# A change to a kernel

A Trainium2 kernel in raw Bass. Each change is traced through the code before it is run; then its result is given, and at the end why.

## The inputs

From the reference program:

~~~python
kernel_name = 'mk_gnn_ffn_d2_gnn_r32_7d6529'
~~~

The reference program's inputs, by name, type and shape:

~~~text
x: float32 [512, 512]
src: int32 [16384]
dst: int32 [16384]
edge_attr_16: float32 [16384, 16]
edge_weight: float32 [16384]
L0_gnn_Wq: float32 [512, 512]
L0_gnn_bq: float32 [512]
L0_gnn_Wk: float32 [512, 512]
L0_gnn_bk: float32 [512]
L0_gnn_Wv: float32 [512, 512]
L0_gnn_bv: float32 [512]
L0_gnn_Wo: float32 [512, 512]
L0_gnn_bo: float32 [512]
L0_gnn_We: float32 [16, 8]
L0_gnn_be: float32 [8]
L0_ffn_router_w: float32 [512, 8]
L0_ffn_router_b: float32 [8]
L0_ffn_gate_up_proj: float32 [8, 512, 2048]
L0_ffn_gate_up_proj_bias: float32 [8, 2048]
L0_ffn_down_proj: float32 [8, 1024, 512]
L0_ffn_down_proj_bias: float32 [8, 512]
L1_gnn_ln_gamma: float32 [512]
L1_gnn_ln_beta: float32 [512]
L1_gnn_cheb_W: float32 [5, 512, 512]
L1_gnn_cheb_b: float32 [512]
L1_gnn_lin_W: float32 [512, 512]
L1_gnn_lin_b: float32 [512]
L1_ffn_Wr: float32 [8, 512]
L1_ffn_br: float32 [8]
L1_ffn_W1: float32 [8, 512, 1024]
L1_ffn_b1: float32 [8, 1024]
L1_ffn_W2: float32 [8, 1024, 512]
L1_ffn_b2: float32 [8, 512]
~~~

## The kernel

This version passes the check below. Parts that the changes do not touch are left out, as marked.

~~~python
from contextlib import ExitStack
import concourse.bass as bass
from concourse import mybir
from concourse.alu_op_type import AluOpType as ALU
ACT = mybir.ActivationFunctionType
F32 = mybir.dt.float32
F16 = mybir.dt.float16
I32 = mybir.dt.int32
U32 = mybir.dt.uint32
AX_X = mybir.AxisListType.X
P = 128
X_SCALE = 16.0
W_SCALE = 256.0
XW_BACK = 1.0 / (X_SCALE * W_SCALE)
EDGE_SCALE = 4096.0
EB_SCALE = 64.0
LAP_SCALE = 64.0
# ... lines 18 to 23 stand in the diff
    def add(self, ins):
        self.k += 1
        ins.then_inc(self.sem, 1)
# ... lines 27 to 30 left out
def build_network(nc, a, out):
    N, D = a["x"].shape
    T = N // P
    K = D // P
    C = a["src"].shape[0] // P
    H = a["be"].shape[0]
    HD = D // H
    NG = 32
    GN = N // NG
    GP = P // GN
    NE = a["router_b"].shape[0]
    J = a["chunks0"].shape[1]
    W = 64
    S = 160
    TAIL = S - P
    MORE = 2 * N // (S + 1)
    PASSES = NE + MORE
    OFF = 256
    assert D == 512 and N == 512 and T == 4 and C % 8 == 0 and GN * H == P and J == 8 and NE == 8
    ctx = ExitStack()
    with ctx:
        def sb(name, shape, dt):
            return ctx.enter_context(nc.sbuf_tensor(name, shape, dt))
        def sem(name):
            return ctx.enter_context(nc.semaphore(name))
        KB = 256
        r_stage = sb("r_stage", [P, 24 * KB], F32)
        r_split = sb("r_split", [P, 48 * KB], F32)
        r_gnn = sb("r_gnn", [P, 48 * KB], F32)
        r_work = sb("r_work", [P, 28 * KB], F32)
        r_mid = sb("r_mid", [P, 16 * KB], F32)
        x_sb = sb("x_sb", [P, T, D], F32)
# ... lines 63 to 65 left out
        def view(region, start_kb, n, dt, pattern=None, **sizes):
            per = 2 if dt == F16 else 1
            ap = region[:, int(start_kb * KB):int(start_kb * KB) + n // per]
            if dt != F32:
                ap = ap.bitcast(dt)
            return ap.rearrange(pattern, **sizes) if pattern else ap
# ... lines 72 to 74 left out
        lap_hi = view(r_lap, 0, T * N, F16, "p (t n) -> p t n", t=T)
        lap_lo = view(r_lap, 4, T * N, F16, "p (t n) -> p t n", t=T)
        EC = P // 16
        attr = view(r_work, 0, C // EC * P, F32, "p (g e) -> p g e", e=P)
        xn = view(r_work, 16, T * D, F32, "p (t d) -> p t d", t=T)
# ... lines 80 to 84 left out
        qkvo_lo = [view(r_gnn, 8 * m + 4, K * D, F16, "p (k n) -> p k n", k=K) for m in range(4)]
        v_sb = view(r_mid, 0, T * D, F32, "p (t d) -> p t d", t=T)
        score = view(r_mid, 8, T * P, F32, "p (t h k) -> p t h k", t=T, h=H)
        iota_i = view(r_mid, 10, N, F32).bitcast(I32)
# ... lines 89 to 91 left out
        bv_bc = view(r_gnn, 40, D, F32)
        bo_bc = view(r_gnn, 42, D, F32)
# ... lines 94 to 102 left out
        src_hot = [view(r_work, 14 * b, GC * N, F16, "p (c n) -> p c n", c=GC) for b in range(2)]
        dst_hi = [view(r_work, 14 * b + 4, GC * N, F16, "p (c n) -> p c n", c=GC) for b in range(2)]
        dst_lo = [view(r_work, 14 * b + 8, GC * N, F16, "p (c n) -> p c n", c=GC) for b in range(2)]
        ebd = [view(r_work, 14 * b + 12, GC * 2 * P, F16, "p (c s q) -> p c s q", c=GC, s=2) for b in range(2)]
# ... lines 107 to 109 left out
        src_hot_n = [view(r_work, 7 * b, GC * N, F16, "p (c n) -> p c n", c=GC) for b in range(NB)]
        dst_n = [[view(r_work, 7 * b + 4 + 0.5 * s, GC * W, F16, "p (c n) -> p c n", c=GC) for s in range(2)]
                 for b in range(NB)]
        ebd_n = [view(r_work, 7 * b + 5, GC * 2 * P, F16, "p (c s q) -> p c s q", c=GC, s=2) for b in range(NB)]
        rel_hot = [view(r_lap, 4.5 + 0.5 * b, GC * W, F16, "p (c w) -> p c w", c=GC) for b in range(2)]
        GROUPS = ((0, 1), (1, 2), (2, T))
        prob = [view(r_work, t, H * 32, F32) for t in range(T)]
        probT = [view(r_work, 4 + t, H * 32, F32, "p (h n) -> p h n", h=H) for t in range(T)]
        oT_hi = [view(r_work, 8 + t, K * P, F16, "p (k n) -> p k n", k=K) for t in range(T)]
        oT_lo = [view(r_work, 12 + t, K * P, F16, "p (k n) -> p k n", k=K) for t in range(T)]
        share_of = view(r_work, 24, T * H * 2, F32, "p (t h g) -> p t h g", t=T, h=H)
        lap_f = [view(r_gnn, 2 * t, N, F32) for t in range(T)]
        gl_b = [view(r_work, 0.625 * b, S, F32) for b in range(2)]
        ac_b = [view(r_work, 1.25 + 0.625 * b, S, F32) for b in range(2)]
        ah_b = [view(r_work, 2.5 + 0.3125 * b, S, F16) for b in range(4)]
        al_b = [view(r_work, 3.75 + 0.3125 * b, S, F16) for b in range(4)]
        yT = view(r_work, 5, K * S, F32, "p (k s) -> p k s", k=K)
        xg_hi = [view(r_work, 8 + 8 * b, K * S, F16, "p (k s) -> p k s", k=K) for b in range(2)]
# ... lines 128 to 133 stand in the diff
        cheb_raw = {4: view(r_gnn, 8, K * D, F32, "p (k n) -> p k n", k=K),
                    3: view(r_gnn, 16, K * D, F32, "p (k n) -> p k n", k=K),
                    1: view(r_gnn, 40, K * D, F32, "p (k n) -> p k n", k=K),
                    2: view(r_split, 24, K * D, F32, "p (k n) -> p k n", k=K),
                    0: view(r_split, 32, K * D, F32, "p (k n) -> p k n", k=K),
                    5: view(r_split, 40, K * D, F32, "p (k n) -> p k n", k=K)}
        cheb_all = r_gnn[:, :].bitcast(F16)
        bk = [view(r_mid, 8 * b, T * D, F32, "p (t d) -> p t d", t=T) for b in range(2)]
        bk_hi = view(r_work, 0, T * D, F16, "p (t d) -> p t d", t=T)
        bk_lo = view(r_work, 4, T * D, F16, "p (t d) -> p t d", t=T)
        xT_f = [view(r_work, 2 * k, N, F32) for k in range(K)]
        out_t = [view(r_work, 16 + 2 * t, D, F32) for t in range(T)]
        iota_n = sb("iota_n", [P, N], F16)
# ... lines 147 to 162 left out
        stats = sb("stats", [P, T, 6], F32)
# ... lines 164 to 174 left out
        rows = [view(r_mid, 0.5 * i, P, F32) for i in range(2)]
        cb_bc = sb("cb_bc", [P, D], F32)
        lb_bc = sb("lb_bc", [P, D], F32)
# ... lines 178 to 183 left out
        bias_sel = [view(r_work, 24, MORE * cols_of[f] * NE, F32, "p (i c e) -> p i c e", i=MORE, c=cols_of[f])
                    for f in range(2)]
        b_out = [view(r_mid, 1 + 2 * f, D, F32)[0:NE, :] for f in range(2)]
# ... lines 187 to 215 left out
        combp = sb("combp", [P, T, PASSES + 2], F32)
        share = sb("share", [P, T, 2, PASSES + 2], F16)
# ... lines 218 to 223 stand in the diff
        list_f = sb("list_f", [1, 24], F32)
        list_i = [sb(f"list_i{f}", [1, 24], I32) for f in range(2)]
        x_dram = [nc.dram_tensor(f"x_dram{f}", [N + 1 + S, D], F32, kind="Internal").ap() for f in range(2)]
        pb = [ctx.enter_context(nc.psum_tensor(f"pb{i}", [P, 512], F32)) for i in range(8)]
# ... lines 228 to 276 left out
        laphi_ready = sem("laphi_ready")
        laplo_ready = sem("laplo_ready")
# ... lines 279 to 284 left out
        place_psum = sem("place_psum")
        list_ready = sem("list_ready")
# ... lines 287 to 293 stand in the diff
        moe_tables = sem("moe_tables")
        cheb_in = [sem(f"cheb_in{m}") for m in range(K + 2)]
# ... lines 296 to 302 left out
        out_done = sem("out_done")
        class Expert:
            def __init__(self, f):
                self.f = f
                self.parts = 2 - f
                self.chunk = self.parts * K * P + D
# ... lines 309 to 325 left out
                self.xghi = sem(f"{g}xghi_ready")
# ... lines 327 to 329 left out
                self.y_psum = sem(f"{g}y_psum")
                self.y_act = sem(f"{g}y_act")
                self.y_dve = sem(f"{g}y_dve")
                self.y_sent = sem(f"{g}y_sent")
                self.y_free = sem(f"{g}y_free")
# ... lines 335 to 351 left out
        ex = [Expert(f) for f in range(2)]
# ... lines 353 to 383 left out
        def _(sp):
            sp.dma_start(x_sb[:, :, :], a["x"].rearrange("(t p) d -> p t d", p=P)).then_inc(x_in, 16)
            for dst, name in ((src_i, "src"), (dst_i, "dst"), (w_f, "edge_weight")):
                sp.dma_start(dst, a[name].rearrange("(c p) -> c p", p=P)).then_inc(edges_in, 16)
            for m, name in enumerate(("Wq", "Wk", "Wv", "Wo")):
                sp.dma_start(w_raw[m].rearrange("p (k n) -> p k n", k=K),
                             a[name].rearrange("(k p) n -> p k n", p=P)).then_inc(wraw_in[m], 16)
                if m == 0:
                    sp.dma_start(attr, a["attr"]).then_inc(attr_in, 16)
                    sp.dma_start(we_b, a["WeB"]).then_inc(attr_in, 16)
            chunks = [a["chunks0"], a["chunks1"]]
            def load_chunk(x, e, w, c):
                if not (isinstance(e, int) and e == 0 and c < 4):
                    sp.wait_ge(x.whi, e * J + (c - 3))
                    sp.wait_ge(x.wlo, e * J + (c - 3))
                s = chunks[x.f].rearrange("e j p n -> p e j n")[:, bass.ds(w, 1), c:c + 1, :]
                sp.dma_start(x.stage(c), s.rearrange("p e j n -> p (e j n)")).then_inc(x.w_in[c % 4], 16)
            def load_matrix(m):
                sp.dma_start(cheb_raw[m], a["cheb_lin"][m].rearrange("(k p) n -> p k n", p=P)).then_inc(cheb_in[m], 16)
            def keep_x(f):
                rows = x_dram[f][1:N + 1, :].rearrange("(t p) d -> p t d", p=P)
                for t in range(T):
                    sp.dma_start(rows[:, t, :], x_sb[:, t, :]).then_inc(x_kept[f], 16)
                for s, n in enumerate((P, TAIL)):
                    o = N + 1 + s * P
                    sp.dma_start(x_dram[f][o:o + n, :], x_sb[0:n, 0, :]).then_inc(x_kept[f], 16)
            def more_experts(f):
                x = ex[f]
                n = count_more(f, sp)
                w = sp.value_load(list_i[f][0:1, 8:9], min_val=0, max_val=NE - 1)
                for c in range(AHEAD):
                    load_chunk(x, NE, w, c)
                def body(e, par):
                    w = sp.value_load(list_i[f][0:1, bass.ds(e - NE + 8, 1)], min_val=0, max_val=NE - 1)
                    for c in range(AHEAD, J):
                        load_chunk(x, e, w, c)
                    v = sp.value_load(list_i[f][0:1, bass.ds(e - NE + 9, 1)], min_val=0, max_val=NE - 1)
                    for c in range(AHEAD):
                        load_chunk(x, e + 1, v, c)
                further(sp, n, body)
                return n + (NE - 1)
            for c in range(J):
                load_chunk(ex[0], 0, 0, c)
            sp.wait_ge(x1_ready, T)
            keep_x(0)
            for c in range(J):
                load_chunk(ex[0], 1, 1, c)
            for m, e0, e1 in ((4, 2, 4), (3, 4, 6), (1, 6, NE)):
                load_matrix(m)
                with sp.Fori(e0, e1) as e:
# ... lines 434 to 443 stand in the diff
            for c in range(AHEAD):
                load_chunk(ex[1], 0, 0, c)
            load_matrix(0)
            load_matrix(5)
            for c in range(AHEAD, J):
                load_chunk(ex[1], 0, 0, c)
            sp.wait_ge(xn_ready, 4 * T)
            keep_x(1)
            with sp.Fori(1, NE) as e:
# ... lines 453 to 461 stand in the diff
            nc.gpsimd.memset(mask[:, :], 1.0).then_inc(iota_step, 1)
            nc.gpsimd.memset(zeros[:, :], 0.0).then_inc(tables, 1)
            nc.gpsimd.iota(iota_i, pattern=[[1, N]], base=0, channel_multiplier=0).then_inc(iota_step, 1)
# ... lines 465 to 472 left out
            nc.gpsimd.tensor_copy(iota_n[:, :], iota_i).then_inc(tables, 1)
# ... lines 474 to 491 left out
            nc.gpsimd.iota(spare_i[:, :], pattern=[[P, 2]], base=N + 1, channel_multiplier=1).then_inc(rank_step, 1)
# ... lines 493 to 499 left out
            nc.gpsimd.memset(slots[:, :, :, :], 0.0).then_inc(moe_tables, 1)
            def send_back(f, e):
                x = ex[f]
                pool.wait_ge(x.slots_ready, e + 1)
                nc.gpsimd.tensor_scalar(vacant[:, :], slots[:, e, :, 0], 0.0, None, ALU.is_equal)\
                    .then_inc(x.rows_ready, 1)
                pool.wait_ge(x.rows_ready, 4 * e + 1)
                nc.gpsimd.tensor_tensor(vacant[:, :], vacant[:, :], spare_row[:, :], ALU.mult).then_inc(x.rows_ready, 1)
                pool.wait_ge(x.rows_ready, 4 * e + 2)
                nc.gpsimd.tensor_tensor(vacant[:, :], vacant[:, :], slots[:, e, :, 0], ALU.add).then_inc(x.rows_ready, 1)
                pool.wait_ge(x.rows_ready, 4 * e + 3)
                nc.gpsimd.tensor_copy(rows_i[:, e, :], vacant[:, :]).then_inc(x.rows_ready, 1)
                pool.wait_ge(x.rows_ready, 4 * e + 4)
                pool.wait_ge(x.y_act, e + 1)
                pool.wait_ge(x.y_dve, e + 1)
                if e == 0:
                    pool.wait_ge(x_kept[f], x.x_store)
                pool.indirect_dma_start(x_dram[f], bass.IndirectOffsetOnAxis(ap=rows_i[:, e, 0:1], axis=0),
                                        y_sb[:, 0, :], None, compute_op=ALU.add).then_inc(x.y_sent, 16)
                pool.indirect_dma_start(x_dram[f], bass.IndirectOffsetOnAxis(ap=rows_i[0:TAIL, e, 1:2], axis=0),
                                        y_sb[0:TAIL, 1, :], None, compute_op=ALU.add).then_inc(x.y_sent, 16)
                pool.wait_ge(x.y_sent, 32 * (e + 1))
# ... lines 522 to 534 stand in the diff
            inv_sqrt(2)
            inv_sqrt(3)
            inv_sqrt(4)
            send_all(1)
        @block.scalar
        def _(act):
# ... lines 541 to 543 left out
            act.dma_start(rows[0][:, :], a["gate_up_bias"].rearrange("e (j p) -> (e j) p", p=P)).then_inc(small_in, 16)
            for name, r, n in rows1:
                s = a[name].rearrange("e (j p) -> (e j) p" if name == "b1" else "(j p) -> j p", p=P)
                act.dma_start(rows[1][r:r + n, :], s).then_inc(small_in, 16)
            for dst, name in ((bv_bc, "bv"), (bo_bc, "bo"), (be_bc, "be"), (rt_b[0][:, :], "router_b"), (rt_b[1][:, :], "br")):
                act.dma_start(dst, a[name].partition_broadcast(P)).then_inc(small_in, 16)
            for f, name in enumerate(("router_w", "WrT")):
                act.dma_start(rt_raw[f][:, :, :], a[name].rearrange("(k p) e -> p k e", p=P)).then_inc(small_in, 16)
            for f, name in enumerate(("down_bias", "b2")):
                act.dma_start(b_out[f], a[name]).then_inc(small_in, 16)
            def x_hi(n):
                for k in range(K):
                    act.wait_ge(xt_psum, K * n + k + 1)
                    nc.scalar.activation(xT_hi[:, k, :], pb[4 + k][:, :], ACT.Copy, scale=X_SCALE)\
                        .then_inc(xhi_ready, 1)
            def node_hi(f):
                act.wait_ge(xn_ready, T * (2 if f == 0 else 4))
                for t in range(T):
                    nc.scalar.activation(xn_hi[:, t, :], xn[:, t, :], ACT.Copy, scale=X_SCALE)\
                        .then_inc(xnhi_ready, 1)
            def weight_hi(x, e, c):
# ... lines 565 to 567 left out
                nc.scalar.activation(x.hi(c), x.stage(c), ACT.Copy, scale=W_SCALE).then_inc(x.whi, 1)
            def qkvo_hi_part(m):
                act.wait_ge(wraw_in[m], 16)
                nc.scalar.activation(qkvo_hi[m], w_raw[m].rearrange("p (k n) -> p k n", k=K), ACT.Copy,
                                     scale=W_SCALE).then_inc(qw_hi, 1)
            def qk_out(i):
                act.wait_ge(qk_psum, i + 1)
                dst, c = (qT, i) if i < K else (kT, i - K)
                nc.scalar.activation(dst[:, c, :], pb[(4 + i) % 8][:, :], ACT.Identity, bias=cols[:, i // K, c:c + 1],
                                     scale=XW_BACK).then_inc(qk_ready, 1)
# ... lines 578 to 590 left out
            for c in range(AHEAD):
                weight_hi(ex[0], 0, c)
            act.wait_ge(scatter_psum, 1)
            act.wait_ge(score_psum, T)
            def edge_sums(t):
                nc.scalar.activation(adj[:, t, :], pb[t][:, :], ACT.Copy, scale=1.0 / EDGE_SCALE,
# ... lines 597 to 601 left out
            def head_out(t):
                act.wait_ge(o_psum, 4 * (t + 1))
                nc.scalar.activation(oT_hi[t], pb[t][:, :].rearrange("p (k n) -> p k n", k=K), ACT.Copy,
                                     scale=X_SCALE).then_inc(ohi_ready, 1)
# ... lines 606 to 618 left out
            def act_hi(x, s, j, early):
# ... lines 620 to 622 left out
                nc.scalar.activation(ah_b[j % 4], ac_b[j % 2], ACT.Copy,
                                     scale=X_SCALE * XW_BACK if x.f == 0 else X_SCALE).then_inc(x.ahi, 1)
            def expert_step(x, e, j, par, first=False):
                b, s = j % 2, e * J + j
                if j == 3 and not first:
                    turn_in(x, e - 1)
                if first and x.f == 0 and j == 2:
                    act.wait_ge(lapf_ready, T)
# ... lines 631 to 636 stand in the diff
                        act.wait_ge(x.act, s - 1)
                    nc.scalar.activation(gl_b[b], x.hid_bank(0, b), ACT.Gelu_apprx_sigmoid,
                                         bias=at_expert(bias[0], e, j), scale=XW_BACK).then_inc(x.gate, 1)
                else:
                    if not (first and j < 2):
                        act.wait_ge(x.alo, s - 1)
                    nc.scalar.activation(ac_b[b], x.hid_bank(0, b), ACT.Gelu, bias=at_expert(bias[1], e, j),
# ... lines 644 to 653 stand in the diff
                    nc.scalar.activation(yT[:, d, :], out_bank(d), ACT.Identity,
                                         bias=at_expert(bias[x.f], p, x.out_col + d), scale=XW_BACK / SHARE)\
                        .then_inc(x.yt_act, 1)
            def weigh(x, p):
                act.wait_ge(x.y_psum, p + 1)
                act.wait_ge(x.slots_ready, p + 1)
                act.wait_ge(x.y_free, p + 1)
                nc.scalar.activation(y_sb[:, 0, :], pb[4][:, :], ACT.Identity, scale=at_slot(p, 0))\
                    .then_inc(x.y_act, 1)
            def gathered_hi(x, e, par):
                for i in range(2):
                    act.wait_ge(x.xg_psum, e * 4 + (i + 1))
                    nc.scalar.activation(xg_hi[par][:, 2 * i:2 * i + 2, :],
                                         pb[4 + i][:, :].rearrange("p (k n) -> p k n", k=2)[:, :, 0:S],
                                         ACT.Copy).then_inc(x.xghi, 1)
            def experts(f):
                x = ex[f]
# ... lines 671 to 684 left out
                act.wait_ge(more_ready, f + 1)
                further(act, n, body)
# ... lines 687 to 693 stand in the diff
                act.wait_ge(cheb_in[m], 16)
                if m in (2, 1):
                    act.wait_ge(cheb_lo, K * (4 - m))
                elif m == 0:
                    act.wait_ge(laplo_ready, T)
                elif m == K + 1:
                    act.wait_ge(cheb_lo, K * 4)
                for k in range(K):
                    nc.scalar.activation(cheb_at(m, k, 0), cheb_raw[m][:, k, :], ACT.Copy, scale=W_SCALE)\
                        .then_inc(cheb_hi, 1)
# ... lines 704 to 713 stand in the diff
                                     scale=cols[:, 2, k:k + 1]).then_inc(xf_ready, 1)
                act.wait_ge(xf_ready, k + 1)
                nc.scalar.activation(xT_hi[:, k, :], xT_f[k], ACT.Copy).then_inc(xhi_ready, 1)
            act.wait_ge(ex[0].down, last * J + J)
            for c in range(AHEAD):
                weight_hi(ex[1], 0, c)
            for i in range(4):
                for t in range(T):
# ... lines 722 to 724 left out
                    nc.scalar.activation(bk_hi[:, t, :], bk[i % 2][:, t, :], ACT.Copy,
                                         scale=B_SCALE if i < 3 else B_SCALE / 2).then_inc(bhi_ready, 1)
                cheb_part_hi(i + 2)
# ... lines 728 to 731 left out
            experts(1)
        @block.vector
# ... lines 734 to 740 stand in the diff
                for t in range(T - 1):
                    ch.add(V.bn_aggr(mv[:, t, :], stats[:, t, :]))
                ch.link(V.bn_aggr(mv[:, T - 1, :], stats[:, T - 1, :]))
                V.tensor_scalar(var_eps[:, :], mv[:, :, 1], LN_EPS, None, ALU.add).then_inc(var_ready, 1)
                if meanwhile:
                    meanwhile()
                dve.wait_ge(rstd_ready, n + 1)
                if again:
                    ch.link(V.tensor_copy(rstd1[:, :], rstd[:, :]))
# ... lines 750 to 755 stand in the diff
                    V.tensor_scalar(dst[:, t, :], x_sb[:, t, :], mv[:, t, 0:1], rstd[:, t:t + 1], ALU.subtract,
                                    ALU.mult).then_inc(xn_ready, 1)
            def x_lo(n):
                for k in range(K):
                    dve.wait_ge(xhi_ready, K * n + k + 1)
                    V.scalar_tensor_tensor(xT_lo[:, k, :], pb[4 + k][:, :], X_SCALE, xT_hi[:, k, :], ALU.mult,
                                           ALU.subtract).then_inc(xlo_ready, 1)
            def node_lo(f):
                for t in range(T):
                    dve.wait_ge(xnhi_ready, T * f + t + 1)
                    V.scalar_tensor_tensor(xn_lo[:, t, :], xn[:, t, :], X_SCALE, xn_hi[:, t, :], ALU.mult,
                                           ALU.subtract).then_inc(xnlo_ready, 1)
            def weight_lo(x, e, c):
                dve.wait_ge(x.whi, e * J + (c + 1))
                V.scalar_tensor_tensor(x.lo(c), x.stage(c), W_SCALE, x.hi(c), ALU.mult, ALU.subtract)\
                    .then_inc(x.wlo, 1)
            def qkvo_lo_part(m):
                dve.wait_ge(qw_hi, m + 1)
                V.scalar_tensor_tensor(qkvo_lo[m].rearrange("p k n -> p (k n)"), w_raw[m], W_SCALE,
                                       qkvo_hi[m].rearrange("p k n -> p (k n)"), ALU.mult, ALU.subtract)\
                    .then_inc(qw_lo, 1)
            dve.wait_ge(x_in, 16)
            layernorm(0, xn)
# ... lines 779 to 786 left out
            ch.link(V.tensor_scalar(span[:, 0:1], span[:, 0:1], float(N - W), None, ALU.min))
            V.tensor_tensor(span[:, 2:3], span[:, 1:2], span[:, 0:1], ALU.subtract)
            V.tensor_scalar(rel_r, dst_r, span[:, 0:1], None, ALU.subtract).then_inc(edge_rows, 1)
            V.tensor_scalar(before_me[:, :], iota_n[:, 0:P], slot_id[:, 0:1], None, ALU.is_gt)
# ... lines 791 to 827 left out
            for f in range(2):
                dve.wait_ge(rt_split, f + 1)
                V.scalar_tensor_tensor(rt_lo[f][:, :, :].rearrange("p k e -> p (k e)"),
                                       rt_raw[f][:, :, :].rearrange("p k e -> p (k e)"), W_SCALE,
                                       rt_hi[f][:, :, :].rearrange("p k e -> p (k e)"), ALU.mult,
                                       ALU.subtract).then_inc(rt_split_lo, 1)
# ... lines 834 to 869 left out
            def near_hots(i, b, free):
# ... lines 871 to 874 left out
                V.tensor_tensor(pairs(rel_hot[b % 2]),
                                bc(iota_n[:, 0:W].rearrange("p (m two) -> p m two", two=2), 1, GC),
                                bc(rel_2[:, at(0, GC), :], 2, W // 2), ALU.is_equal).then_inc(rel_ready, 1)
# ... lines 878 to 945 left out
            def turned(t):
# ... lines 947 to 1000 left out
            def choose(f):
# ... lines 1002 to 1007 left out
                if f == 0:
                    V.tensor_tensor(rsum[:, :], top[:, :, 1], top[:, :, 0], ALU.subtract).then_inc(rt_logit, 1)
# ... lines 1010 to 1091 left out
            def slots_of(x, e):
                dve.wait_ge(x.slots_psum, e + 1)
                V.tensor_copy(slots[:, bass.ds(e, 1), 0, :].rearrange("p e c -> p (e c)"), slot_bank(0))
                V.tensor_copy(slots[0:TAIL, bass.ds(e, 1), 1, :].rearrange("p e c -> p (e c)"), slot_bank(1))\
# ... lines 1096 to 1101 left out
            def weigh(x, p):
                dve.wait_ge(x.y_psum, p + 1)
                dve.wait_ge(x.slots_ready, p + 1)
                dve.wait_ge(x.y_free, p + 1)
                V.tensor_scalar(y_sb[0:TAIL, 1, :], pb[5][0:TAIL, :], at_slot(p, 1), None, ALU.mult)\
                    .then_inc(x.y_dve, 1)
# ... lines 1108 to 1115 left out
            def laplacian(t):
                dve.wait_ge(dinv_psum, T)
                V.scalar_tensor_tensor(lap_f[t], adj[:, t, :], ndinv[:, t:t + 1], pb[3][:, :], ALU.mult, ALU.mult)\
                    .then_inc(lapf_ready, 1)
            def laplacian_lo():
                for t in range(T):
                    dve.wait_ge(laphi_ready, t + 1)
                    V.tensor_tensor(lap_lo[:, t, :], lap_f[t], lap_hi[:, t, :], ALU.subtract)\
                        .then_inc(laplo_ready, 1)
            def act_lo(x, s, j):
                dve.wait_ge(x.ahi, s + 1)
                V.scalar_tensor_tensor(al_b[j % 4], ac_b[j % 2], X_SCALE * XW_BACK if x.f == 0 else X_SCALE,
                                       ah_b[j % 4], ALU.mult, ALU.subtract).then_inc(x.alo, 1)
            def expert_step(x, e, j, par, first=False):
                b, s = j % 2, e * J + j
# ... lines 1131 to 1136 stand in the diff
                    dve.wait_ge(x.gate, s + 1)
                    V.scalar_tensor_tensor(ac_b[b], x.hid_bank(1, b), at_expert(bias[0], e, J + j), gl_b[b], ALU.add,
# ... lines 1139 to 1152 stand in the diff
                slots_of(x, 0)
                to_slots(x, 1)
                to_aux(x, 1)
# ... lines 1156 to 1172 left out
                        list_biases(f)
                def body(e, par):
                    for j in range(J):
# ... lines 1176 to 1204 stand in the diff
                dve.wait_ge(term_psum, T * i + t + 1)
                p = pb[4 * (i % 2) + t][:, :]
                if i < 2:
                    ins = V.tensor_scalar(bk[i][:, t, :], p, XW_BACK, None, ALU.mult)
                else:
                    ins = V.scalar_tensor_tensor(bk[i % 2][:, t, :], p, XW_BACK, bk[i % 2][:, t, :], ALU.mult,
                                                 ALU.subtract)
                ins.then_inc(term_ready, 1)
            def term_lo(i, t):
                dve.wait_ge(bhi_ready, T * i + t + 1)
                V.scalar_tensor_tensor(bk_lo[:, t, :], bk[i % 2][:, t, :], B_SCALE if i < 3 else B_SCALE / 2,
                                       bk_hi[:, t, :], ALU.mult, ALU.subtract).then_inc(blo_ready, 1)
            for i in range(4):
# ... lines 1218 to 1222 left out
                cheb_part_lo(i + 2)
                if i == 0:
                    dve.wait_ge(late_in, 32)
                    ch.link(V.tensor_tensor(x_sb[:, :, :], x_sb[:, :, :], bc(lb_bc[:, :], 1, T), ALU.add))
                if i == 2:
                    dve.wait_ge(blo_ready, 3 * T)
                    ch.link(V.tensor_tensor(bk[0], bk[0], bc(cb_bc[:, :], 1, T), ALU.subtract))
            for t in range(T):
# ... lines 1231 to 1233 left out
                (ch.add if t < T - 1 else ch.link)(V.tensor_tensor(x_sb[:, t, :], x_sb[:, t, :], out_t[t], ALU.add))
            for t in range(T):
                dve.wait_ge(lin_psum, t + 1)
                (ch.add if t < T - 1 else ch.link)(V.scalar_tensor_tensor(
                    x_sb[:, t, :], pb[4 + t][:, :], XW_BACK, x_sb[:, t, :], ALU.mult, ALU.add))
            layernorm(4, xn)
# ... lines 1240 to 1244 left out
            V.tensor_tensor(logit[:, :, :], logit[:, :, :], bc(rmax[:, :], 2, NE), ALU.subtract).then_inc(rt_logit, 1)
            dve.wait_ge(rt_exp, 2)
            ch.link(V.tensor_reduce(rsum[:, :], logit[:, :, :], AX_X, ALU.add))
            ch.link(V.reciprocal(rsum[:, :], rsum[:, :]))
            ch.link(V.tensor_tensor(logit[:, :, :], logit[:, :, :], bc(rsum[:, :], 2, NE), ALU.mult))
# ... lines 1250 to 1255 stand in the diff
            def mm3(o, sh, sl, mh, ml, start, stop):
                MM(o, sh, mh, start=start, stop=False)
                MM(o, sh, ml, start=False, stop=False)
                return MM(o, sl, mh, start=False, stop=stop)
            def transpose_x(n):
                for k in range(K):
                    for t in range(T):
                        pe.wait_ge(xn_ready, T * n + t + 1)
                        last = nc.tensor.transpose(pb[4 + k][:, t * P:(t + 1) * P], xn[:, t, k * P:(k + 1) * P],
# ... lines 1265 to 1271 left out
            def edges_turn():
                pe.wait_ge(edge_rows, 1)
                for n, r in enumerate((src_r, dst_r, rel_r, w_f)):
# ... lines 1275 to 1277 left out
            def rows_turn():
                pe.wait_ge(small_in, 16 * 15)
                nr = NE * J + 4 * K
                nc.tensor.transpose(pb[2][:, 0:P], rows[0][:, :], ident[:, :]).then_inc(rows_psum, 1)
                nc.tensor.transpose(pb[2][:, P:P + nr], rows[1][0:nr, :], ident[0:nr, 0:nr])
# ... lines 1283 to 1330 left out
            def scatter(i, b, bufs, c0, hot, hi, lo, ebd_b, firsts=None, after=None):
                pe.wait_ge(hot_ready, i * bufs + (b + 1))
                for c in range(GC):
# ... lines 1334 to 1339 left out
                    for t in range(T):
# ... lines 1341 to 1343 left out
                        last = MM(pb[6 + t // 2][:, 256 * (t % 2):256 * (t % 2) + 256], w,
                                  ebd_b[:, c, :, :].rearrange("p s q -> p (s q)"), start=False, stop=False,
                                  skip_group_check=True)
# ... lines 1347 to 1398 left out
            def keep_busy(bank, n):
                for _ in range(n):
                    MM(pb[bank][:, :], zeros[:, :], iota_n[:, :], start=True, stop=True)
            keep_busy(4, 14)
# ... lines 1403 to 1420 left out
            def positions(f):
                pe.wait_ge(comb_ready, f + 1)
                for t in range(T):
                    o = pb[2][:, (2 * T + t) * NE:(2 * T + t + 1) * NE]
                    MM(o, before_me[:, :], chosen[:, t, :], start=True, stop=t == 0)
                    for s in range(t):
                        MM(o, ones_h[:, :], chosen[:, s, :], start=False, stop=s == t - 1)
                for t in range(T):
                    last = MM(pb[2][:, 3 * T * NE:(3 * T + 1) * NE], ones_h[:, :], chosen[:, t, :], start=t == 0,
                              stop=t == T - 1)
                last.then_inc(place_psum, 1)
            def slot_rows(x, e):
                pe.wait_ge(x.aux_ready, e + 1)
                for s in range(2):
                    at = slice(P * s, min(P * s + P, S))
                    for t in range(T):
                        for part in range(2):
# ... lines 1438 to 1449 stand in the diff
                            slot_rows(x, g)
                        for t in range(T):
                            o = OFF * (k % 2)
                            last = MM(pb[4 + 2 * part + k // 2][:, o:o + S], src[:, t, k * P:(k + 1) * P],
                                      to_slot[:, t, :], start=t == 0, stop=t == T - 1)
                        if k % 2 == 1:
                            last.then_inc(x.xg_psum, 1)
            def into_hidden(x, e, j, par, first=False):
# ... lines 1458 to 1460 left out
                if not (first and j < 2):
                    pe.wait_ge(x.act, s - 1)
                if j == 0:
                    pe.wait_ge(x.xghi, 2 * e + 2)
                    pe.wait_ge(x.xglo, 2 * e + 2)
                wh, wl = x.hi(j), x.lo(j)
                for part in range(x.parts):
                    for k in range(K):
                        last = mm3(x.hid_bank(part, b), x.hid_w(wh, part, k), x.hid_w(wl, part, k), xg_hi[par][:, k, :],
                                   xg_lo[par][:, k, :], k == 0, k == K - 1)
                last.then_inc(x.hid_psum, 1)
            def out_of_hidden(x, e, j, first=False):
# ... lines 1473 to 1475 left out
                if j == 0 and not first:
                    pe.wait_ge(x.yt_act, 2 * e)
                    pe.wait_ge(x.yt_dve, 2 * e)
                for d in range(K):
                    wh, wl = x.out_w(x.hi(j), d), x.out_w(x.lo(j), d)
                    o = out_bank(d)
                    MM(o, wh, ah_b[j % 4], start=j == 0 and d % 2 == 0, stop=False, skip_group_check=True)
                    MM(o, wh, al_b[j % 4], start=False, stop=False, skip_group_check=True)
# ... lines 1484 to 1492 stand in the diff
                    nc.tensor.transpose(pb[4][:, d * P:(d + 1) * P], yT[:, d, 0:P], ident[:, :])
                for d in range(K):
                    last = nc.tensor.transpose(pb[5][0:TAIL, d * P:(d + 1) * P], yT[:, d, P:S], ident[:, :])
# ... lines 1496 to 1510 stand in the diff
                pe.wait_ge(xnhi_ready, T * (f + 1))
                pe.wait_ge(xnlo_ready, T * (f + 1))
                gather(x, 0, True)
# ... lines 1514 to 1526 left out
                further(pe, n, body)
                last = n + (NE - 1)
# ... lines 1529 to 1535 stand in the diff
            pe.wait_ge(x1_ready, T)
            route(0)
            for t in range(T):
                pe.wait_ge(diag_ready, t + 1)
                MM(pb[3][:, t * P:(t + 1) * P], ones[:, :], diag[:, t, :], start=True, stop=True)\
                    .then_inc(dinv_psum, 1)
# ... lines 1542 to 1547 stand in the diff
            def through(m, bank, stop):
                pe.wait_ge(cheb_hi, K * (CHEB_ORDER.index(m) + 1))
                pe.wait_ge(cheb_lo, K * (CHEB_ORDER.index(m) + 1))
# ... lines 1551 to 1557 left out
            def propagate(i, bank):
                pe.wait_ge(laplo_ready, T)
                pe.wait_ge(bhi_ready, T * i)
                pe.wait_ge(blo_ready, T * i)
                for t in range(T):
                    at = slice(t * P, (t + 1) * P)
                    for r in range(T):
                        last = mm3(pb[bank + t][:, :], lap_hi[:, r, at], lap_lo[:, r, at], bk_hi[:, r, :],
# ... lines 1566 to 1596 left out
    E, J, P = 8, 8, 128
# ... lines 1598 to 1632 left out
~~~

## The check

Each version is built for the chip and then run in the instruction-level simulator with its race detector on. The run must end, and the outputs must be finite and agree with the reference within bounds. A version can fail by a data race, a semaphore race, a deadlock, NaN or inf, wrong values, a read of memory that it has not written, or a refusal by the build. The simulator fills memory that was never written with NaN and refuses most reads of bytes that still belong to an earlier tile.

## Change 1, to the kernel above

~~~diff
--- before.py
+++ after.py
@@ -18,6 +18,7 @@
 B_SCALE = 64.0
 LN_EPS = 1e-5
 SHARE = 4096.0
+Y_SCALE = 16.0
 class Chain:
     def __init__(self, eng, sem):
         self.eng, self.sem, self.base, self.k = eng, sem, 0, 0
@@ -128,6 +129,9 @@
         xg_lo = [view(r_work, 9.25 + 8 * b, K * S, F16, "p (k s) -> p k s", k=K) for b in range(2)]
         to_slot = view(r_work, 10.5, T * S, F16, "p (t s) -> p t s", t=T)
         y_sb = view(r_work, 12, 2 * D, F32, "p (s d) -> p s d", s=2)
+        back_hot = [view(r_work, 18.5 + s, N, F16) for s in range(2)]
+        back_hi = view(r_work, 20.5, 2 * D, F16, "p (s d) -> p s d", s=2)
+        back_lo = view(r_work, 22.5, 2 * D, F16, "p (s d) -> p s d", s=2)
         xn_hi = view(r_mid, 8, T * D, F16, "p (t d) -> p t d", t=T)
         xn_lo = view(r_mid, 12, T * D, F16, "p (t d) -> p t d", t=T)
         CHEB_ORDER = (4, 3, 2, 1, 0, 5)
@@ -218,6 +222,8 @@
         aux = sb("aux", [P, T, 2, 2], F16)
         slots = sb("slots", [P, PASSES + 2, 2, 2], F32)
         vacant = sb("vacant", [P, 2], F32)
+        back_node = sb("back_node", [P, 2], F32)
+        back_share = sb("back_share", [P, 2], F32)
         spare_i = sb("spare_i", [P, 2], I32)
         spare_row = sb("spare_row", [P, 2], F32)
         rows_i = sb("rows_i", [P, PASSES + 2, 2], U32)
@@ -287,7 +293,13 @@
         more_ready = sem("more_ready")
         rank_step = sem("rank_step")
         x_kept = [sem(f"x_kept{f}") for f in range(2)]
-        x_back = sem("x_back")
+        x_back = [sem(f"x_back{t}") for t in range(T)]
+        back_tab = sem("back_tab")
+        back_hot_ready = sem("back_hot_ready")
+        back_hi_ready = sem("back_hi_ready")
+        back_lo_ready = sem("back_lo_ready")
+        back_psum = sem("back_psum")
+        x_added = sem("x_added")
         xnhi_ready = sem("xnhi_ready")
         xnlo_ready = sem("xnlo_ready")
         late_in = sem("late_in")
@@ -434,10 +446,10 @@
                     for c in range(J):
                         load_chunk(ex[0], e, e, c)
             last = more_experts(0)
-            sp.wait_ge(ex[0].y_free, last + 2)
+            sp.wait_ge(ex[0].y_free, last + 1)
             rows = x_dram[0][1:N + 1, :].rearrange("(t p) d -> p t d", p=P)
             for t in range(T):
-                sp.dma_start(x_sb[:, t, :], rows[:, t, :]).then_inc(x_back, 16)
+                sp.dma_start(x_sb[:, t, :], rows[:, t, :]).then_inc(x_back[t], 16)
             sp.wait_ge(ex[0].whi, last * J + (J + AHEAD))
             sp.wait_ge(ex[0].wlo, last * J + (J + AHEAD))
             load_matrix(2)
@@ -453,9 +465,14 @@
                 for c in range(J):
                     load_chunk(ex[1], e, e, c)
             last = more_experts(1)
-            sp.wait_ge(ex[1].y_free, last + 2)
-            sp.dma_start(out, x_dram[1][1:N + 1, :]).then_inc(out_done, 16)
-            sp.wait_ge(out_done, 16)
+            sp.wait_ge(ex[1].y_free, last + 1)
+            rows = x_dram[1][1:N + 1, :].rearrange("(t p) d -> p t d", p=P)
+            for t in range(T):
+                sp.dma_start(x_sb[:, t, :], rows[:, t, :]).then_inc(x_back[t], 16)
+            for t in range(T):
+                sp.wait_ge(x_added, T + t + 1)
+                sp.dma_start(out[t * P:(t + 1) * P, :], x_sb[:, t, :]).then_inc(out_done, 16)
+            sp.wait_ge(out_done, 16 * T)
         @block.gpsimd
         def _(pool):
             nc.gpsimd.memset(ident[:, :], 0.0).then_inc(iota_step, 1)
@@ -522,13 +539,13 @@
                 nc.gpsimd.memset(settled[:, f, 1 + e:2 + e], 0.0).then_inc(x.y_free, 1)
             def send_all(f):
                 nc.gpsimd.memset(settled[:, f, 0:1], 0.0).then_inc(ex[f].y_free, 1)
-                for e in range(NE):
+                for e in range(NE - 1):
                     send_back(f, e)
                 n = count_more(f, pool)
                 with pool.If(n > 0):
                     for i in range(MORE):
                         with pool.If(n > i):
-                            send_back(f, NE + i)
+                            send_back(f, NE - 1 + i)
                         nc.gpsimd.memset(settled[:, f, 1 + PASSES + i:2 + PASSES + i], 0.0)
             inv_sqrt(1)
             send_all(0)
@@ -631,6 +648,8 @@
                 if first and x.f == 1 and j == 0:
                     act.wait_ge(cheb_lo, (K + 2) * K)
                 weight_hi(x, e, j + AHEAD)
+                if j == 4 and not first:
+                    weigh(x, e - 1)
                 act.wait_ge(x.hid_psum, s + 1)
                 if x.f == 0:
                     if not (first and j < 2):
@@ -644,10 +663,8 @@
                                          scale=XW_BACK).then_inc(x.act, 1)
                 if not (first and j == 0):
                     act_hi(x, s - 1, (j - 1) % J, first and j < 5)
-                if j == 4:
+                if j == 6:
                     gathered_hi(x, e + 1, 1 - par)
-                if j == 6 and not first:
-                    weigh(x, e - 1)
             def turn_in(x, p):
                 act.wait_ge(x.down, (p + 1) * J)
                 for d in range(2):
@@ -687,7 +704,11 @@
                 last = n + (NE - 1)
                 act_hi(x, last * J + (J - 1), J - 1, False)
                 turn_in(x, last)
-                weigh(x, last)
+                act.wait_ge(x.y_psum, last + 1)
+                act.wait_ge(back_tab, 2 * f + 1)
+                for s, n in enumerate((P, TAIL)):
+                    nc.scalar.activation(back_hi[0:n, s, :], pb[4 + s][0:n, :], ACT.Identity,
+                                         scale=back_share[0:n, s:s + 1]).then_inc(back_hi_ready, 1)
                 return last
             def cheb_part_hi(n):
                 m = CHEB_ORDER[n]
@@ -704,10 +725,10 @@
             last = experts(0)
             act.dma_start(cb_bc[:, :], a["cheb_b"].partition_broadcast(P)).then_inc(late_in, 16)
             act.dma_start(lb_bc[:, :], a["lin_b"].partition_broadcast(P)).then_inc(late_in, 16)
+            cheb_part_hi(0)
+            cheb_part_hi(1)
             for t in range(T):
                 nc.scalar.activation(lap_hi[:, t, :], lap_f[t], ACT.Copy).then_inc(laphi_ready, 1)
-            for n in range(2):
-                cheb_part_hi(n)
             for k in range(K):
                 act.wait_ge(xt_psum, 2 * K + k + 1)
                 nc.scalar.activation(xT_f[k], pb[4 + k][:, :], ACT.Identity, bias=cols[:, 3, k:k + 1],
@@ -734,7 +755,7 @@
         def _(dve):
             ch = Chain(dve, dch)
             V = nc.vector
-            def layernorm(n, dst, again=False, done=0, meanwhile=None):
+            def layernorm(n, dst, again=False, done=0, meanwhile=None, meanwhile2=None):
                 for t in range(done, T - 1):
                     ch.add(V.bn_stats(stats[:, t, :], x_sb[:, t, :]))
                 ch.link(V.bn_stats(stats[:, T - 1, :], x_sb[:, T - 1, :]))
@@ -750,6 +771,8 @@
                     ch.link(V.tensor_tensor(var_eps[:, :], mv[:, :, 1], rstd1[:, :], ALU.mult))
                     ch.link(V.tensor_tensor(var_eps[:, :], var_eps[:, :], rstd1[:, :], ALU.mult))
                     V.tensor_scalar(var_eps[:, :], var_eps[:, :], LN_EPS, None, ALU.add).then_inc(var_ready, 1)
+                    if meanwhile2:
+                        meanwhile2()
                     dve.wait_ge(rstd_ready, n + 2)
                     ch.link(V.tensor_tensor(rstd[:, :], rstd[:, :], rstd1[:, :], ALU.mult))
                 for t in range(T):
@@ -1131,6 +1154,8 @@
                 if j == 3 and not first:
                     turn_in(x, e - 1)
                 weight_lo(x, e, j + AHEAD)
+                if j == 4 and not first:
+                    weigh(x, e - 1)
                 if x.f == 0:
                     if not (first and j < 2):
                         dve.wait_ge(x.alo, s - 1)
@@ -1139,14 +1164,12 @@
                                            ALU.mult).then_inc(x.act, 1)
                 if not (first and j == 0):
                     act_lo(x, s - 1, (j - 1) % J)
-                if j == 4:
+                if j == 6:
                     gathered_lo(x, e + 1, 1 - par)
                     slots_of(x, e + 1)
-                if j == 5:
+                if j == 7:
                     to_slots(x, e + 2)
                     to_aux(x, e + 2)
-                if j == 6 and not first:
-                    weigh(x, e - 1)
             def experts(f):
                 x = ex[f]
                 gathered_lo(x, 0, 0)
@@ -1176,29 +1199,47 @@
                         expert_step(x, e, j, par)
                 further(dve, n, body)
                 last = n + (NE - 1)
+                V.tensor_scalar(back_share[:, :], slots[:, bass.ds(last, 1), :, 1:2].rearrange("p e s c -> p (e s c)"),
+                                Y_SCALE, None, ALU.mult).then_inc(back_tab, 1)
+                V.tensor_scalar(back_node[:, :], slots[:, bass.ds(last, 1), :, 0:1].rearrange("p e s c -> p (e s c)"),
+                                1.0, None, ALU.subtract).then_inc(back_tab, 1)
                 act_lo(x, last * J + (J - 1), J - 1)
+                dve.wait_ge(back_tab, 2 * f + 2)
+                for s in range(2):
+                    V.tensor_scalar(back_hot[s], iota_n[:, :], back_node[:, s:s + 1], None, ALU.is_equal)\
+                        .then_inc(back_hot_ready, 1)
                 turn_in(x, last)
-                weigh(x, last)
-            def laplacian_lo():
-                for t in range(T):
-                    dve.wait_ge(laphi_ready, t + 1)
-                    V.tensor_tensor(lap_lo[:, t, :], lap_f[t], lap_hi[:, t, :], ALU.subtract)\
-                        .then_inc(laplo_ready, 1)
-            def cheb_part_lo(n):
+                dve.wait_ge(x.y_psum, last + 1)
+                for s, n in enumerate((P, TAIL)):
+                    dve.wait_ge(back_hi_ready, 2 * f + s + 1)
+                    V.scalar_tensor_tensor(back_lo[0:n, s, :], pb[4 + s][0:n, :], back_share[0:n, s:s + 1],
+                                           back_hi[0:n, s, :], ALU.mult, ALU.subtract).then_inc(back_lo_ready, 1)
+            def add_back(f, t):
+                dve.wait_ge(x_back[t], 16 * (f + 1))
+                dve.wait_ge(back_psum, T * f + t + 1)
+                V.scalar_tensor_tensor(x_sb[:, t, :], pb[t][:, :], 1.0 / Y_SCALE, x_sb[:, t, :], ALU.mult, ALU.add)\
+                    .then_inc(x_added, 1)
+            def cheb_part_lo(n, a=0, b=K):
                 m = CHEB_ORDER[n]
-                for k in range(K):
+                for k in range(a, b):
                     dve.wait_ge(cheb_hi, n * K + k + 1)
                     V.scalar_tensor_tensor(cheb_at(m, k, 1), cheb_raw[m][:, k, :], W_SCALE, cheb_at(m, k, 0), ALU.mult,
                                            ALU.subtract).then_inc(cheb_lo, 1)
             experts(0)
-            laplacian_lo()
-            for n in range(2):
-                cheb_part_lo(n)
-            dve.wait_ge(x_back, 16 * T)
-            layernorm(2, xn, again=True)
+            def stats_of(t):
+                dve.wait_ge(x_added, t + 1)
+                ch.add(V.bn_stats(stats[:, t, :], x_sb[:, t, :]))
+            add_back(0, 0)
+            for t in range(1, T):
+                add_back(0, t)
+                stats_of(t - 1)
+            dve.wait_ge(x_added, T)
+            layernorm(2, xn, True, T - 1, lambda: cheb_part_lo(0, 0, 2), lambda: cheb_part_lo(0, 2, K))
             for k in range(K):
                 dve.wait_ge(xhi_ready, 2 * K + k + 1)
                 V.tensor_tensor(xT_lo[:, k, :], xT_f[k], xT_hi[:, k, :], ALU.subtract).then_inc(xlo_ready, 1)
+            cheb_part_lo(1)
+            laplacian_lo()
             for c in range(AHEAD):
                 weight_lo(ex[1], 0, c)
             def term(i, t):
@@ -1250,6 +1291,8 @@
             choose(1)
             places(1)
             experts(1)
+            for t in range(T):
+                add_back(1, t)
         @block.tensor
         def _(pe):
             MM = nc.tensor.matmul
@@ -1438,12 +1481,15 @@
                             last = MM(slot_bank(s), to_slot[:, t, at], aux[:, t, part, :], start=t + part == 0,
                                       stop=t + part == T)
                 last.then_inc(x.slots_psum, 1)
-            def gather(x, g, first=False):
+            def gather(x, g, first=False, turned=False):
                 pe.wait_ge(x.slot_ready, g + 1)
                 if not first:
                     pe.wait_ge(x.xghi, 2 * g)
                     pe.wait_ge(x.xglo, 2 * g)
                     pe.wait_ge(x.slots_ready, g)
+                if turned:
+                    pe.wait_ge(x.y_act, g - 1)
+                    pe.wait_ge(x.y_dve, g - 1)
                 for part, src in enumerate((xn_hi, xn_lo)):
                     for k in range(K):
                         if part == 1 and k == 2:
@@ -1484,9 +1530,6 @@
                     last = MM(o, wl, ah_b[j % 4], start=False, stop=j == J - 1, skip_group_check=True)
                 last.then_inc(x.down, 1)
             def turn_out(x, p):
-                pe.wait_ge(x.xghi, 2 * p + 6)
-                turn_last(x, p)
-            def turn_last(x, p):
                 pe.wait_ge(x.yt_act, 2 * p + 2)
                 pe.wait_ge(x.yt_dve, 2 * p + 2)
                 for d in range(K):
@@ -1496,15 +1539,15 @@
                 last.then_inc(x.y_psum, 1)
             def step(x, e, j, par, first=False):
                 into_hidden(x, e, j, par, first)
-                if j == 3:
-                    gather(x, e + 1)
+                if j == 5:
+                    gather(x, e + 1, turned=not first)
                 if first and x.f == 0 and j == LAG:
                     pe.wait_ge(lapf_ready, T)
                 if j >= LAG:
                     out_of_hidden(x, e, j - LAG, first)
                 elif not first:
                     out_of_hidden(x, e - 1, j + J - LAG)
-                if j == 5 and not first:
+                if j == 3 and not first:
                     turn_out(x, e - 1)
             def experts(f):
                 x = ex[f]
@@ -1529,7 +1572,22 @@
                 for j in range(J - LAG, J):
                     out_of_hidden(x, last, j)
                 pe.wait_ge(x.xghi, last * 2 + 4)
-                turn_last(x, last)
+                turn_out(x, last)
+                pe.wait_ge(back_hot_ready, 2 * f + 2)
+                for part, (y, ready) in enumerate(((back_hi, back_hi_ready), (back_lo, back_lo_ready))):
+                    if part == 0:
+                        for s, n in enumerate((P, TAIL)):
+                            pe.wait_ge(ready, 2 * f + s + 1)
+                            for t in range(T):
+                                MM(pb[t][:, :], back_hot[s][0:n, t * P:(t + 1) * P], y[0:n, s, :], start=s == 0,
+                                   stop=False, skip_group_check=True)
+                    else:
+                        pe.wait_ge(ready, 2 * f + 2)
+                        for t in range(T):
+                            for s, n in enumerate((P, TAIL)):
+                                last = MM(pb[t][:, :], back_hot[s][0:n, t * P:(t + 1) * P], y[0:n, s, :], start=False,
+                                          stop=s == 1, skip_group_check=True)
+                            last.then_inc(back_psum, 1)
             keep_busy(1, 12)
             transpose_x(1)
             x_split(1)
@@ -1542,6 +1600,7 @@
             keep_busy(1, 14)
             positions(0)
             experts(0)
+            keep_busy(6, 30)
             transpose_x(2)
             pe.wait_ge(cheb_hi, K)
             pe.wait_ge(cheb_lo, K)
~~~

### Trace

1. Hunks in order.
 - `Y_SCALE`: a constant, 16.
 - `back_hot`, `back_hi`, `back_lo`: views of `r_work` from 18.5 to 24.5 KiB.
 - `back_node`, `back_share`: two [128,2] fp32 tables.
 - `x_back` becomes four semaphores; six new ones are added.
 - SP: waits `last + 1`, reloads `x_sb` for both layers, stores `out` in four pieces.
 - Pool: sends back one expert fewer.
 - ACT: weighing moves from j=6 to j=4, gathered hi from j=4 to j=6; a new tail writes `back_hi`; Chebyshev splits go before `lap_hi`.
 - DVE: the same moves, the hot tables, `back_lo`, `add_back`, layernorm 2 with two fillers; the second `laplacian_lo` definition goes.
 - PE: gather to j=5, `turn_out` to j=3, matmuls into banks 0 to 3, `keep_busy(6, 30)`.

2. Bytes of the new views. `xg_lo[1]` starts at 17.25 and holds 640 fp16, 1.25 KiB, so it ends at 18.5. `back_hot` takes 18.5–20.5, `back_hi` (1024 fp16) 20.5–22.5, `back_lo` 22.5–24.5. `bias_sel` starts at 24. Does `back_lo` overwrite a bias still needed? It is read by `list_biases` on DVE, which runs after j=0 of expert `NE - 1`, before `back_lo`. DVE writes `back_lo` only after `dve.wait_ge(back_hi_ready, 2 * f + s + 1)`; ACT raises that after its own `turn_in(x, last)`, and `y_psum` follows both `yt_act` and `yt_dve`. The overlap of 0.5 KiB is met only by dead biases. `xn` (16–24) is dead too: `xg_hi[1]` already sits on it during the experts.

3. Banks 4 and 5 in a middle trip, e=3. `gather(4)` runs at j=5, ACT copies it at j=6. `turn_out(2)` runs at j=3 and writes banks 4 and 5, without its old xghi wait. Is the gathered data of expert 3 still being read? `into_hidden(3, j=0)` waits `x.xghi, 2 * e + 2` = 8, and both ACT reads of `gather(3)` precede that. Next, `gather(4, turned=True)` waits `y_act` and `y_dve` >= 3, which `weigh(x, 2)` raises to 3. For e=0, `gather(1)` is unturned and no y exists yet. At the end, `gather(last+1)` waited `y_act >= last`, and PE waits `x.xghi, last * 2 + 4` before `turn_out(x, last)`. Every reuse has its wait. Lo reads appear to use banks 6 and 7, since `gathered_hi` takes only `pb[4 + i]`; `gathered_lo` itself is left out.

4. Can the new order block? ACT at j=4 waits `y_psum >= e`. PE issues that transpose at the end of j=3, after `yt_act` and `yt_dve` >= 2e, which `turn_in` gives at the top of j=3 on each engine. PE's j=3 needs `x.act >= s-1`, made at j=1. `weigh(e-1)` waits `y_free >= e`: one initial memset plus sends 0 to e-2 gives e. PE's j=5 gather then waits for j=4 weighs, which wait for nothing later on PE. At j=6 ACT passes `hid_psum` for j=6, issued after the gather. `to_slots(e+2)` at j=7 follows `gathered_lo` and `slots_of` at j=6, so `to_slot` and `aux` are rewritten after the gather's reads in the same relative order as before. No cycle closes.

5. Pool counts. Sends are 0..6, then `NE - 1 + i` for i < n: 7 onwards, in all 7+n = `last` sends, 0..last-1. `rows_ready` uses 4e with consecutive e. `y_free` ends at 1+last, and SP waits `last + 1`. With n=0 that is 8, met by send 6. With n=1, `weigh(7)` needs 8, then pool sends 7 and reaches 9 = last+1. Exact in both cases.

6. The tables. `slots[..., 0]` holds the row in `x_dram`, which starts nodes at row 1, so subtracting 1.0 gives the node; vacant and tail rows stay 0 from the memset and become -1, which matches nothing in `iota_n`. Was the read of `slots[:, last]` by DVE ordered after DVE's own write, without `slots_ready`? `gather(last+1)` on PE waits `slots_ready, g` = last+1, and DVE waited on that gather's `xg_psum` for `gathered_lo` at j=6. If that hidden wait stands, the write is complete; `slots_of(last+1)` itself prints `slots_psum` of the same gather, whose rows follow the `slots_ready` wait. Closed. `back_node` is read after `back_tab >= 2f+2`; ACT reads `back_share` after 2f+1, which the first of two increments on one FIFO engine gives. The rearrange merges only size-1 dims around s, as the chunk load's "p (e j n)" already does.

7. Reading banks 4 and 5 by two engines. ACT reads `pb[4]`, raises `back_hi_ready`; DVE reads `pb[4]` after that while ACT may read `pb[5]`: different banks. DVE reads `pb[5]` after the second. The PSUM page of the Trainium skill makes collisions a matter of bank and quadrant, so this is clean. `scalar_tensor_tensor` has one PSUM input.

8. Matmuls into `pb[0..3]`. Hidden and out banks: `yt_act`/`yt_dve` waits cover the out bank, and the last `out_of_hidden` covers the activations; DVE's slot read precedes `back_hot` on DVE, which PE waits for. `start=s == 0` in the hi part is the first write of each whole bank; the rest accumulate: hi 128 rows, hi 32 rows, then lo twice. `back_hot[1][0:32]` and `y[0:32, 1, :]` are written. The row tile starts at partition 0 each time, and matmuls complete in order, so `back_psum` on the last covers all four.

9. Values. yT carries 1/SHARE, the slot share SHARE, `back_share` 16; the sum is divided by 16 in `add_back`. fp16 hi plus lo keeps the accuracy; 16·w·y is far below fp16's top.

10. `x_sb` reload. SP reads `x_dram` after `y_free`, which follows `y_sent`, which follows `x_kept`, so stores from `x_sb` are complete. `x_back[t]` is 16 then 32; each is one DMA per layer. `x_added` reaches 4, then 4+t+1, matching SP's `T + t + 1`; `out_done` is 64 = 16·T. Rows t·128+p match the layout.

11. Layernorm 2: `stats_of` covers t=0,1,2, `done = T - 1` leaves t=3 to the link. `xn` overwrites the back views only after `back_psum >= 4`. `cheb_part_lo(0)` needs only ACT's `cheb_part_hi(0)`, issued right after `experts(0)`. Does moving it before `lap_hi` clobber `lap_f` (r_gnn 0–8)? The waits (`m == 0` on `laplo_ready`, m=2 and m=1 on `cheb_lo`) fit `cheb_at` placing m at 8m KiB, so m=4 and 3 write 24–40. The definition is left out; nothing printed points to 0–8. `laplacian_lo` remains defined earlier. ACT's `xT_f` waits on transposes, DVE on ACT, and none waits for `laplo_ready` beforehand.

12. `keep_busy(6, 30)`: bank 6's last reader, DVE, precedes `back_hot_ready`. `transpose_x(2)` rewrites banks 4 and 5 after `xn_ready`, later on DVE than its reads.

13. The riskiest access is `turn_out` at j=3 into banks 4 and 5 without the old wait; `pe.wait_ge(x.xghi, 2 * e + 2)` at j=0 closes it, and `turned` closes the other side. Nothing printed fails. The remaining risk lies in the unseen `cheb_at`, bank helpers and `gathered_lo`. The forecast is a pass.

Verdict before the run: it passes the check (chance of passing: 82 in 100).

### Result

The version failed with a data race.

~~~text
RaceCondition: Single-core race (core 0)
WRITE(r_split) without proper synchronization with prior op READ(r_split) which is PE instruction #4912, but this WRITE is only synchronized with PE instructions through #4886. The current op is SDMA packets on HWDGE queue of SP (qSPDynamicHW) engines 0,1,2,3,4,5,6,7,8,9,10,11,12,13,14,15 (#91 on engine 0).
Prior Instruction I-13584 :  PE Matmult out=[dt.float32@pb2_set:[[512, 128], [1, 160]]] in=[dt.float16@r_work_set+1920:[[14336, 128], [1, 160]], dt.float16@r_split_set+13312:[[24576, 128], [1, 128]]] start_tensor_calc=False stop_tensor_calc=False tile_size=(128, 128) tile_position=(0, 0) 
Current Instruction I-646 :  SP DMACopy wait:S[f0_wlo_ready]>=R[SP_tmp_642] out=[dt.float32@r_split_set+6144:[[12288, 128], [512, 4], [1, 512]]] in=[dt.float32@in_cheb_lin_set+524288:[[512, 128], [65536, 4], [1, 512]]] queue=qSPDynamicHW mode=Copy oob_is_err=True cce_op=AluOpType.bypass single_packet=False ant_dge_precooked=True  update:S[cheb_in2]+=16
~~~

## Trying a fix

The DMA into `r_split_set+6144` (fp32, 24 KiB) is `load_matrix(2)`, writing `cheb_raw[2]`. The prior PE matmul takes its 128-column weights at fp16 `+13312`, 26 KiB of the same region, and `al_b[0]` (`r_work_set+1920`) as moving operand: an `out_of_hidden` product, likely of chunk 4.

SP formerly waited for `y_free >= last + 2`, which followed the last expert's send and hence all its products. The change's `last + 1` is reached after the send of expert `last - 1`, weighed at j=4 of expert `last`. The `whi`/`wlo` counts cover the splits, not PE's remaining reads; the message has PE only through #4886, not #4912.

SP needs PE's last `down`, `last * J + J`. Restoring `last + 2` would deadlock. Waiting before `load_matrix(2)` also covers matrices 0 and 5; layer 1 loads no matrix afterwards.

~~~diff
--- before.py
+++ after.py
@@ -453,4 +453,5 @@
             sp.wait_ge(ex[0].whi, last * J + (J + AHEAD))
             sp.wait_ge(ex[0].wlo, last * J + (J + AHEAD))
+            sp.wait_ge(ex[0].down, last * J + J)
             load_matrix(2)
             for c in range(AHEAD):
~~~

Each `out_of_hidden` raises `down` once, eight times per expert, so `last * J + J` is the final count; ACT already waits for it before `weight_hi(ex[1], 0, c)`. All weight reads then precede the three matrix loads into `r_split`. PE's last products need neither these loads nor the reload of `x_sb`, issued earlier, so no cycle closes. The remaining risk is a second fault behind this one, in the new tail or layer 1, where left-out bank helpers matter. Chance of passing: 85 in 100.

The patched version passed the check.

The run confirms that the race is gone and that no second fault stood behind it in the check; the patched version was not run on a chip. The patch cures the fault: the full `down` count follows PE's last read of the weights. Layer 1's first `load_chunk` calls, behind it on SP, now wait for it too, as they waited behind `last + 2` before the change. That the chunk is 4 rests on left-out lines and was marked likely.

## Why change 1 failed

A DMA that overwrites bytes which an engine reads must be ordered, by a wait, a chain of waits or an explicit drain, behind the last of those reads; the rule follows from the code and the message. Before the change, `last + 2` gave that order: the last expert's send needs its `y_psum`, which follows every `out_of_hidden`. The DMA page of the Trainium skill puts any semaphore wait on the issuing sequencer, so SP's waits alone hold the load back. On a chip nothing in the failing version orders the two either, so weights can be overwritten before they are read; that was not run.

The trace in hindsight. Step 5 stopped short. Its counts are right, but it checked only that `last + 1` is reachable ("Exact in both cases") and took an exact count for a sufficient one; it never listed what else the old `last + 2` ordered. Step 10 followed `y_free` only to `x_dram` and `x_sb`, and step 11 looked at where split Chebyshev matrices land, not at the raw load into `r_split`. Step 13's forecast of a pass is therefore false. Its "Nothing printed fails" was said without asking who last reads the bytes that the printed `load_matrix(2)` overwrites. It was also wrong to call `turn_out` at j=3 the riskiest access and to leave the remaining risk to `cheb_at`, the bank helpers and `gathered_lo`; the fault lay in none of these.

Three printed places would have raised it: `cheb_raw` entry 2 in `r_split`; SP's `load_matrix(2)` after only `y_free >= last + 1` and the split counts; PE's trailing `for j in range(J - LAG, J)` before `turn_out(x, last)`. The exact placement of `x.hi(c)` is not printed, but ACT's own wait for `ex[0].down` before it splits layer 1's first weights makes the question plain.

Step 12's claim about bank 6's last reader, and step 11's placement of `cheb_at`, rested on lines not printed; the run of the patched version reports no race there. Step 6 misplaces some zeros: `slots_of` copies slot 0 on all 128 partitions and slot 1 up to `TAIL`, so vacant entries there hold copied matmul results, and only the rows of slot 1 past `TAIL` keep the memset; its conclusion does not depend on this.

To carry over. When a wait's count is lowered, list every later access, read or write, that relied on the old count, and find for each an order that remains behind the last conflicting access to those bytes; a reachable count shows only that the wait can be met.
